# A change to a kernel

A Trainium2 kernel in raw Bass. Each change is traced through the code before it is run; then its result is given, and at the end why.

## The inputs

From the reference program:

~~~python
kernel_name = 'mk_xattn_seq_d2_seqx_r4_8c29da'
~~~

The reference program's inputs, by name, type and shape:

~~~text
x: float32 [2, 512, 320]
ctx_768: float32 [2, 1024, 192]
L0_xattn_w_q: float32 [320, 320]
L0_xattn_w_k: float32 [192, 320]
L0_xattn_w_v: float32 [192, 320]
L0_xattn_w_k_dis: float32 [192, 320]
L0_xattn_w_v_dis: float32 [192, 320]
L0_xattn_w_out: float32 [320, 320]
L0_xattn_b_out: float32 [320]
L1_xattn_Wq: float32 [320, 320]
L1_xattn_Wk: float32 [192, 320]
L1_xattn_Wv: float32 [192, 320]
L1_xattn_Wo: float32 [320, 320]
L1_xattn_bo: float32 [320]
~~~

## The kernel

This version passes the check below. Parts that the changes do not touch are left out, as marked.

~~~python
import concourse.bass as bass
import numpy as np
from concourse import mybir
from contextlib import ExitStack
ALU = mybir.AluOpType
ACT = mybir.ActivationFunctionType
AX = mybir.AxisListType
F32 = mybir.dt.float32
BF16 = mybir.dt.bfloat16
F32R = mybir.dt.float32r
def two_layer_cross_attention(nc, x, ctx_768, w_q0, w_k0, w_v0, w_kd0, w_vd0, w_out0, b_out0,
                              w_q1, w_k1, w_v1, w_o1, b_o1, out):
    B, SQ, DM = x.shape
    SK, DC = ctx_768.shape[1:]
    P = 128
    NT = B * SQ // P
    TB = NT // B
    NKT = SK // P
    H0, D0, NS, TOK = 8, 40, 3, 16
    SETS = (0, SK - TOK, TOK)
    KEY0 = NS * TOK
    COL0 = H0 * KEY0
    H1, D1, GH = 20, 16, 4
    GW = GH * D1
    GB = H1 // GH
    NG = B * GB
    CH = [(0, 128), (128, 128), (256, 64)]
    CC = [(0, 128), (128, 64)]
    HC = [(0, 3), (3, 3), (6, 2)]
    NPAIR = [(0, 0), (0, 1), (0, 2), (1, 0), (1, 1), (2, 0)]
    STK = len(NPAIR) * D1
    PB = 3
    BUF = 3
    LEAD = 12
    UNITS = GH * TB * 2
    MAX_BANK = [[0, 1, 0], [1, 0, 7, 1], [0, 7, 1, 0, 7], [1, 0, 7, 1], [0, 7, 1, 0], [1, 0, 1], [0, 1, 7, 0, 1], [7, 0, 1, 7]]
    PLACE = [sum(len(m) for m in MAX_BANK[:kt]) for kt in range(NKT)]
    KT_LEAD = PLACE.index(UNITS - LEAD)
    BANK_AT = sum(MAX_BANK, [])
    assert len(BANK_AT) == UNITS
    FREED_BY = []
    for at in range(UNITS):
        FREED_BY.append(next(d for d in range(1, UNITS + 1) if BANK_AT[at - d] == BANK_AT[at]))
    TAIL_BANK = (0, 1, 3, 4)
    k_parts = nc.dram_tensor("k_parts", [3, B * DM, SK], BF16, kind="Internal").ap()
    q_parts = nc.dram_tensor("q_parts", [3, B * DM, SQ], BF16, kind="Internal").ap()
    with ExitStack() as ctx:
        def sb(name, shape, dt=F32):
            return ctx.enter_context(nc.sbuf_tensor(name, shape, dt))
        def passing(*tensors):
            with ExitStack() as place:
                return [place.enter_context(nc.sbuf_tensor(name, shape, F32)) for name, shape in tensors]
        def sem(name):
            return ctx.enter_context(nc.semaphore(name))
# ... lines 55 to 83 left out
        U = sb("U", [P, B, 3, DM])
# ... lines 85 to 88 left out
        (wo1,) = passing(("wo1", [P, 3, DM]))
        parts = sb("parts", [P, PB, 3, 512], BF16)
        rest = sb("rest", [P, 2, 512])
        x0Tl, wq0h, wq0l = passing(("x0Tl", [P, 2, B * SQ]), ("wq0h", [P, 3, DM]), ("wq0l", [P, 3, DM]))
        _, cTl = passing(("KS_first_buffers", [P, (BUF - 1) * GH * SK // 2]), ("cTl", [P, 1, B * SK]))
        KS = sb("KS", [P, BUF, GH, SK], BF16)
        QS = sb("QS", [P, BUF, GH, SQ], BF16)
        q0T = QS[:, :, :, :].rearrange("p a b c -> p (a b c)").bitcast(F32).rearrange(
            "p (c t) -> p c t", c=3)
        V = sb("V", [P, NG, NKT, GW])
        VS = sb("VS", [P, BUF, NKT, GH, 2 * D1])
        vs = VS[:, :, :, :, :].rearrange("p a k h d -> p (a k h d)")
        wk1, wv1 = (vs[:, n * 2 * DM:(n + 1) * 2 * DM].rearrange("p (c n) -> p c n", c=2) for n in range(2))
        wq1 = vs[:, 4 * DM:7 * DM].rearrange("p (c n) -> p c n", c=3)
        probs = sb("probs", [P, 4, 2, SQ])
        pr = probs[:, :, :, :].rearrange("p a b c -> p (a b c)")
        nk, nv = 3 * B * 3 * KEY0, 3 * B * COL0
        k0bd = pr[:, 0:nk].rearrange("p (c b n) -> p c b n", c=3, b=B)
        v0bd = pr[:, nk:nk + nv].rearrange("p (c b n) -> p c b n", c=3, b=B)
        pT = pr[:, nk + nv:nk + nv + 2 * COL0].rearrange("p (r n) -> p r n", r=2)
        o_rec = sb("o_rec", [P, TB * GH])
        mx = sb("mx", [P, BUF, UNITS])
        neg = sb("neg", [P, TB * GH])
        neg_r = sb("neg_r", [P, TB * GH])
        one = sb("one", [P, TB * GH])
        neg_p = sb("neg_p", [P, 3, GH, TB], BF16)
        mT = sb("mT", [3 * GH, SQ], BF16)
        ps = ctx.enter_context(nc.psum_tensor("ps", [P, 8, 512], F32))
        x_in = [sem(f"x_in{b}") for b in range(B)]
        c_in = [sem(f"c_in{b}") for b in range(B)]
        wq0_in, wkv0_in, wout0_in = sem("wq0_in"), sem("wkv0_in"), sem("wout0_in")
        wq1_in, wk1_in, wv1_in, wo1_in, bias_in = sem("wq1_in"), sem("wk1_in"), sem("wv1_in"), sem("wo1_in"), sem("bias_in")
        id_step, id_ready, mask_step, mask_ready = sem("id_step"), sem("id_ready"), sem("mask_step"), sem("mask_ready")
        zero_ready, ones_ready = sem("zero_ready"), sem("ones_ready")
        xT_mm, x_high, x_low = sem("xT_mm"), sem("x_high"), sem("x_low")
        cT_mm, cT_copied = sem("cT_mm"), sem("cT_copied")
        q0_mm, q0_copied = sem("q0_mm"), sem("q0_copied")
        tok_copied = sem("tok_copied")
        kv0_mm, k0bd_made, v0bd_made = sem("kv0_mm"), sem("k0bd_made"), sem("v0bd_made")
        u_mm, u_copied = sem("u_mm"), sem("u_copied")
        s0_mm, max0_done, sub0_done = sem("s0_mm"), sem("max0_done"), sem("sub0_done")
        exp0_done, sum0_done, rec0_done, norm0_done = sem("exp0_done"), sem("sum0_done"), sem("rec0_done"), sem("norm0_done")
        pT_mm, pT_copied = sem("pT_mm"), sem("pT_copied")
        xb_done, x1_mm, x1_added = sem("xb_done"), sem("x1_mm"), sem("x1_added")
        x1T_mm, x1T_copied, x1b_done = sem("x1T_mm"), sem("x1T_copied"), sem("x1b_done")
        cT_low, x1T_low, w_high, w_low = sem("cT_low"), sem("x1T_low"), sem("w_high"), sem("w_low")
        proj_mm, v_copied = sem("proj_mm"), sem("v_copied")
        hi_done, rest_done, mid_done, lo_done = sem("hi_done"), sem("rest_done"), sem("mid_done"), sem("lo_done")
        stored = [sem(f"stored{k}") for k in range(B * 9)]
        stack_in = [sem(f"stack_in{j}") for j in range(BUF)]
        v_staged, max_mm, max_done = sem("v_staged"), sem("max_mm"), sem("max_done")
        neg_made, neg_step, neg_done, mT_mm, turned_read, m_in = sem("neg_made"), sem("neg_step"), sem("neg_done"), sem("mT_mm"), sem("turned_read"), sem("m_in")
        s_mm, exp_done, pv_mm = sem("s_mm"), sem("exp_done"), sem("pv_mm")
        o_copied, oT_mm, o_rec_done, o_norm = sem("o_copied"), sem("oT_mm"), sem("o_rec_done"), sem("o_norm")
        fT_mm, fT_copied, fT_low, fin_mm, fin_added, out_done = sem("fT_mm"), sem("fT_copied"), sem("fT_low"), sem("fin_mm"), sem("fin_added"), sem("out_done")
        k_units = [[("k", b, c, h) for c in range(3) for h in range(2)] for b in range(B)]
        v_units = [[("v", b, t) for t in range(NKT)] for b in range(B)]
        q_units = [[("q", b, c) for c in range(3)] for b in range(B)]
        STEPS = NT + 4
        k0, k1, v0 = k_units[0], k_units[1], v_units[0]
        plan = [k0[0:1] + v0[0:1], k0[1:2] + v0[1:2], k0[2:3] + v0[2:3], k0[3:4], k0[4:5], k0[5:6], [], [], q_units[0], v0[3:4] + k1[0:1], v0[4:5], v0[5:6]]
        assert len(plan) == STEPS
        late = v0[6:] + k1[1:] + q_units[1] + v_units[1]
        ahead_units = [(0, u) for u in range(UNITS)] + [(1, u) for u in range(LEAD)]
        in_step = {STEPS - 2: 0, STEPS - 1: 3}
        step_units, done = {}, 0
        for step, count in in_step.items():
            step_units[step] = ahead_units[done:done + count]
            done += count
        AHEAD_BANK = [n % 2 for n in range(done)] + [TAIL_BANK[n % len(TAIL_BANK)] for n in range(len(ahead_units) - done)]
        BANK_BEFORE = [max([m for m in range(n) if AHEAD_BANK[m] == AHEAD_BANK[n]], default=None) for n in range(len(ahead_units))]
        tail = []
        for n, u in enumerate(late):
            count = {"k": 2, "q": 4, "v": 3}[u[0]]
            tail.append((u, ahead_units[done:done + count]))
            done += count
        assert done >= len(ahead_units)
        TURN = 2 + next(n for n, (_, units) in enumerate(tail) if (0, UNITS - 1) in units)
        assert TURN < len(tail)
        f_tail = sum(len(step) for step in plan)
        order = [u for step in plan for u in step] + late
        split_no = {u: k for k, u in enumerate(u for u in order if u[0] != "v")}
        PROJ = (5, 6, 7)
        block = ctx.enter_context(nc.Block())
        def group_index(g):
            return g if isinstance(g, int) else g.with_bounds(min_val=0, max_val=NG - 1)
        def xT_bank(u):
            return u if u < 3 else u + 1
        def q0_bank(w):
            return (w + 3 if w < 3 else w + 6) % 4
        split_weights = [(wq0, wq0h, wq0l, 2, wq0_in), (wk1, wk1h, wk1l, 1, wk1_in), (wv1, wv1h, wv1l, 1, wv1_in), (wq1, wq1h, wq1l, 2, wq1_in),
                         (wo1, wo1h, wo1l, 2, wo1_in)]
        def products(w_cols, wh, wl, x_cols, xh, xl):
            whole = wh.shape[1] - 1
            rows = CH[2][1]
            pairs = []
            for k in range(whole):
                pairs += [(wh[:, k, w_cols], xh[:, k, x_cols]), (wh[:, k, w_cols], xl[:, k, x_cols]), (wl[:, k, w_cols], xh[:, k, x_cols])]
            pairs += [(wh[:, whole, w_cols], xh[:, whole, x_cols]), (wl[0:rows, whole, w_cols], xh[0:rows, whole, x_cols])]
            return [(a.bitcast(F32R), b.bitcast(F32R)) for a, b in pairs]
        def outputs_over_sums(g, o):
            dst = attn[:, :, bass.ds(group_index(g), 1), :].rearrange("p q o (h d) -> p q (o h) d", d=D1)
            o = o.rearrange("p (m c) -> p m c", c=2 * D1)[:, :, 0:D1].rearrange("p (q h) d -> p q h d", q=TB)
            return dst, o, o_rec[:, :].rearrange("p (q h) -> p q h", q=TB).unsqueeze(3).to_broadcast([P, TB, GH, D1])
        def load_weight(eng, dst, w, rows, s):
            whole, rest = w.shape[0] // rows, w.shape[0] % rows
            eng.dma_start(dst[0:rows, 0:whole, :], w[0:whole * rows, :].rearrange("(c p) n -> p c n", p=rows)).then_inc(s, 16)
            eng.dma_start(dst[0:rest, whole, :], w[whole * rows:, :]).then_inc(s, 16)
        @block.sync
        def _(sp):
            xv = x.rearrange("b (t p) n -> b p t n", p=P)
            for b in range(B):
                sp.dma_start(xs[:, b * TB:(b + 1) * TB, :], xv[b]).then_inc(x_in[b], 16)
            load_weight(sp, wv0, w_v0, P, wkv0_in)
            load_weight(sp, wvd0, w_vd0, P, wkv0_in)
            load_weight(sp, wout0, w_out0, HC[0][1] * D0, wout0_in)
            for dst, b in ((bias0, b_out0), (bias1, b_o1)):
                sp.dma_start(dst[:, :], b.partition_broadcast(P)).then_inc(bias_in, 16)
            load_weight(sp, wq1, w_q1, P, wq1_in)
            load_weight(sp, wo1, w_o1, P, wo1_in)
            def store(u):
                k = split_no[u]
                sp.wait_ge(lo_done, k + 1)
                r = k % PB
                if u[0] == "q":
                    r0, n = CH[u[2]]
                    dst = q_parts[:, u[1] * DM + r0:u[1] * DM + r0 + n, :].rearrange("a r n -> r a n")
                    sp.dma_start(dst, parts[0:n, r, :, :]).then_inc(stored[k], 16)
                else:
                    r0, n = CH[u[2]]
                    dst = k_parts[:, u[1] * DM + r0:u[1] * DM + r0 + n, u[3] * 512:u[3] * 512 + 512].rearrange("a r n -> r a n")
                    sp.dma_start(dst, parts[0:n, r, :, :]).then_inc(stored[k], 16)
            def load(g, j, stack, scratch, parts_of):
                for n, a in enumerate(parts_of):
                    v = scratch[a, bass.ds(group_index(g) * GW, GW), :].rearrange("(h d) n -> d h n", d=D1)
                    sp.dma_start(stack[n * D1:n * D1 + D1, j, :, :], v).then_inc(stack_in[j], 16)
            def load_k(g, j):
                load(g, j, KS, k_parts, [pk for _, pk in NPAIR])
            def load_q(g, j):
                load(g, j, QS, q_parts, [pq for pq, _ in NPAIR])
            def scratch_written(units):
                for u in units:
                    sp.wait_ge(stored[split_no[u]], 16)
            for u in k_units[0]:
                store(u)
            scratch_written(k_units[0])
            load_k(0, 0)
            load_k(1, 1)
            store(q_units[0][0])
            store(q_units[0][1])
            scratch_written(q_units[0][0:1])
            sp.wait_ge(s0_mm, NT)
            load_q(0, 0)
            for u in q_units[0][2:]:
                store(u)
            for n, u in enumerate(k_units[1] + q_units[1]):
                if n == PB:
                    load_q(1, 1)
                store(u)
            scratch_written(q_units[0][1:] + k_units[1] + q_units[1])
            def max_rows(g, j):
                sp.wait_ge(turned_read, 2 * g if not isinstance(g, int) or g else 1)
                sp.dma_start(QS[STK:STK + 3, j, :, :], mT[:, :]).then_inc(m_in, 16)
# ... lines 252 to 270 left out
        def _(pool):
            def diagonal(m, done):
                pool.affine_select(out=m, in_=m, compare_op=ALU.not_equal, fill=1.0, base=0,
                                   pattern=[[-1, P]], channel_multiplier=1).then_inc(done, 1)
            pool.memset(ident_f[:, :], 0.0).then_inc(id_step, 1)
            pool.memset(ident_b[:, :], 0.0).then_inc(id_step, 1)
            pool.memset(mask_k[:, :], 1.0).then_inc(mask_step, 1)
            pool.wait_ge(id_step, 2)
            diagonal(ident_f[:, :], id_ready)
            diagonal(ident_b[:, :], id_ready)
            mk = mask_k[:, :].rearrange("p (h k) -> p h k", h=3)
            mv = mask_v[:, :].rearrange("p (h k) -> p h k", h=3)
            pool.wait_ge(mask_step, 1)
            pool.affine_select(out=mk, in_=mk, compare_op=ALU.is_ge, fill=0.0, base=0,
                               pattern=[[-D0, 3], [0, KEY0]], channel_multiplier=1).then_inc(mask_step, 1)
            pool.wait_ge(mask_step, 2)
            pool.affine_select(out=mk, in_=mk, compare_op=ALU.is_ge, fill=0.0, base=D0 - 1,
                               pattern=[[D0, 3], [0, KEY0]], channel_multiplier=-1).then_inc(mask_step, 1)
            pool.wait_ge(mask_step, 3)
            pool.tensor_scalar(mask_v[:, :], mask_k[:, :], 0.5, None, ALU.mult).then_inc(mask_step, 1)
            pool.wait_ge(mask_step, 4)
            pool.tensor_scalar(mv[:, :, TOK:2 * TOK], mk[:, :, TOK:2 * TOK], 1.0, None, ALU.mult).then_inc(mask_ready, 1)
            pool.memset(v0bd, 0.0).then_inc(zero_ready, 1)
            pair_of_ones = float(np.array([0x3F803F80], np.uint32).view(np.float32)[0])
            pool.memset(one[:, :], 1.0).then_inc(ones_ready, 1)
            for b in range(B):
                pool.wait_ge(x_in[b], 16)
                pool.wait_ge(xT_mm, 3 * b + 3)
                pool.wait_ge(bias_in, 32)
                xb = xs[:, b * TB:(b + 1) * TB, :]
                pool.tensor_tensor(xb, xb, bias0[:, :].unsqueeze(1).to_broadcast([P, TB, DM]), ALU.add).then_inc(xb_done, 1)
            pool.wait_ge(w_low, 2 * len(split_weights))
            pool.memset(VS[:, :, :, :, :], 1.0).then_inc(ones_ready, 1)
            pool.wait_ge(q0_mm, 3 * B)
            pool.wait_ge(mask_ready, 1)
            pool.wait_ge(zero_ready, 1)
            pool.wait_ge(xb_done, B)
            pool.wait_ge(ones_ready, 2)
            pool.memset(KS[STK:STK + 3, 0:BUF - 1, :, :].rearrange("p a b c -> p (a b c)").bitcast(F32), pair_of_ones).then_inc(ones_ready, 1)
            pool.wait_ge(ones_ready, 3)
            def split(u):
                if u[0] == "v":
                    return
                k = split_no[u]
                n = CH[u[2]][1]
                pool.wait_ge(mid_done, k + 1)
                pool.tensor_tensor(parts[0:n, k % PB, 2, :], rest[0:n, k % 2, :], parts[0:n, k % PB, 1, :],
                                   ALU.subtract).then_inc(lo_done, 1)
            for s in range(STEPS):
                if 1 <= s <= NT:
                    t = s - 1
                    pool.wait_ge(rec0_done, t + 1)
                    e = d0[:, t % 3, :].rearrange("p (g k) -> p g k", k=TOK)
                    rb = rec0[:, t % 2, :].unsqueeze(2).to_broadcast([P, H0 * NS, TOK])
                    pool.tensor_tensor(e, e, rb, ALU.mult).then_inc(norm0_done, 1)
                for u in plan[s - 1] if s else []:
                    split(u)
                if 4 <= s < NT + 4:
                    t = s - 4
                    pool.wait_ge(x1T_mm, t + 1)
                    pool.tensor_tensor(xs[:, t, :], xs[:, t, :], bias1[:, :], ALU.add).then_inc(x1b_done, 1)
            for u in plan[-1]:
                split(u)
            def stage_v(g, j):
                src = V[:, bass.ds(group_index(g), 1), :, :].rearrange("p o k (h d) -> p (o k) h d", h=GH)
                pool.tensor_copy(VS[:, j, :, :, 0:D1], src).then_inc(v_staged, 1)
            def neg_parts(g):
                pool.wait_ge(neg_made, g + 1)
                pool.wait_ge(mT_mm, g)
                pv = [neg_p[:, a, :, :].rearrange("p h q -> p (h q)") for a in range(3)]
                pool.tensor_tensor(pv[0], neg[:, :], one[:, :], ALU.mult).then_inc(neg_step, 1)
                pool.wait_ge(neg_step, g * 3 + 1)
                pool.tensor_tensor(neg_r[:, :], neg[:, :], pv[0], ALU.subtract).then_inc(neg_step, 1)
                pool.wait_ge(neg_step, g * 3 + 2)
                pool.tensor_tensor(pv[1], neg_r[:, :], one[:, :], ALU.mult).then_inc(neg_step, 1)
                pool.wait_ge(neg_step, g * 3 + 3)
                pool.tensor_tensor(pv[2], neg_r[:, :], pv[1], ALU.subtract).then_inc(neg_done, 1)
            def divide(g):
                pool.wait_ge(o_rec_done, g + 1)
                pool.tensor_tensor(*outputs_over_sums(g, o_turned[:, :]), ALU.mult).then_inc(o_norm, 1)
            pool.wait_ge(ones_ready, 3)
            for u, _ in tail:
                split(u)
            neg_parts(0)
            pool.wait_ge(v_copied, B * NKT)
            stage_v(0, 0)
            pool.wait_ge(v_staged, 1)
            pool.memset(KS[STK:STK + 3, BUF - 1, :, :].rearrange("p b c -> p (b c)").bitcast(F32), pair_of_ones).then_inc(ones_ready, 1)
            pool.wait_ge(ones_ready, 4)
            with pool.Fori(0, NG // BUF) as i:
# ... lines 361 to 372 left out
        def _(act):
# ... lines 374 to 377 left out
            def copy_q0(b, c0, c1):
                for c in range(c0, c1):
                    w = 3 * b + c
                    n = HC[c][1] * D0
                    act.wait_ge(q0_mm, w + 1)
                    act.copy(q0T[0:n, c, b * SQ:(b + 1) * SQ], ps[0:n, q0_bank(w), :]).then_inc(q0_copied, 1)
            def copy_context(v):
                qd, c = v // 2, v % 2
                n = CC[c][1]
                act.wait_ge(cT_mm, v + 1)
                act.copy(cT[0:n, c, qd * 512:qd * 512 + 512].bitcast(F32R), ps[0:n, 4 + v % 4, :]).then_inc(cT_copied, 1)
            def weight_high(w, high, low, whole, w_in):
                n = CH[2][1]
                act.wait_ge(w_in, 32)
                act.copy(high[:, 0:whole, :].bitcast(F32R), w[:, 0:whole, :]).then_inc(w_high, 1)
                act.copy(high[0:n, whole, :].bitcast(F32R), w[0:n, whole, :]).then_inc(w_high, 1)
                act.copy(high[n:2 * n, whole, :].bitcast(F32R), w[0:n, whole, :]).then_inc(w_high, 1)
            def x_transposed(b):
                for c, (_, n) in enumerate(CH):
                    act.wait_ge(xT_mm, 3 * b + c + 1)
                    act.copy(x0T[0:n, c, b * SQ:(b + 1) * SQ].bitcast(F32R), ps[0:n, xT_bank(3 * b + c), :]).then_inc(x_high, 1)
            x_transposed(0)
            weight_high(*split_weights[0])
            x_transposed(1)
            load_weight(act, wk0, w_k0, P, wkv0_in)
            load_weight(act, wkd0, w_kd0, P, wkv0_in)
            load_weight(act, wk1, w_k1, P, wk1_in)
            load_weight(act, wv1, w_v1, P, wv1_in)
            copy_q0(0, 0, 3)
            for v in range(4):
                copy_context(v)
            copy_q0(1, 0, 1)
            for v in range(4, 8):
                copy_context(v)
            for w in split_weights[1:]:
                weight_high(*w)
            copy_q0(1, 1, 3)
            for y in range(3 * B):
                b, k = y // 3, y % 3
                act.wait_ge(u_mm, y + 1)
                act.copy(U[:, b, k, :], ps[:, 6 + y % 2, 0:DM]).then_inc(u_copied, 1)
            behind = []
            def second_part():
                while behind:
                    k, n = behind.pop(0)
                    act.wait_ge(rest_done, k + 1)
                    act.copy(parts[0:n, k % PB, 1, :], rest[0:n, k % 2, :]).then_inc(mid_done, 1)
            def take(u, f):
                if len(behind) == 2 or f >= f_tail:
                    second_part()
                act.wait_ge(proj_mm, f + 1)
                if u[0] == "v":
                    g0 = u[1] * GB
                    act.copy(V[:, g0:g0 + GB, u[2], :], ps[:, PROJ[f % 3], 0:DM].rearrange("p (g n) -> p g n", g=GB)).then_inc(v_copied, 1)
                    return
                k = split_no[u]
                n = CH[u[2]][1]
                if k >= PB:
                    act.wait_ge(stored[k - PB], 16)
                act.copy(parts[0:n, k % PB, 0, :], ps[0:n, PROJ[f % 3], :]).then_inc(hi_done, 1)
                behind.append((k, n))
            def mT_copy(g, bank=7):
                act.wait_ge(mT_mm, g + 1)
                if not isinstance(g, int):
                    act.wait_ge(m_in, g * 16)
                act.copy(mT[:, :], ps[:, bank, :].bitcast(BF16)[0:3 * GH, 0:SQ]).then_inc(turned_read, 1)
            f = 0
            for s in range(STEPS):
                if s < NT:
                    act.wait_ge(sub0_done, s + 1)
                    act.activation(d0[:, s % 3, :], d0[:, s % 3, :], ACT.Exp, scale=float(D0) ** -0.5).then_inc(exp0_done, 1)
                second_part()
                if 2 <= s < NT + 2:
                    t = s - 2
                    act.wait_ge(pT_mm, t + 1)
                    if t >= 2:
                        act.wait_ge(x1_mm, t - 1)
                    act.copy(pT[:, t % 2, :], ps[:, 2, 0:COL0]).then_inc(pT_copied, 1)
                if 4 <= s < NT + 4:
                    t = s - 4
                    act.wait_ge(x1T_mm, t + 1)
                    act.copy(xT[:, 0:2, t * P:(t + 1) * P].bitcast(F32R), ps[:, 4, 0:2 * P].rearrange("p (c n) -> p c n", c=2)).then_inc(x1T_copied, 1)
                    act.copy(xT[0:64, 2, t * P:(t + 1) * P].bitcast(F32R), ps[0:64, 4, 2 * P:3 * P]).then_inc(x1T_copied, 1)
                for u in plan[s]:
                    take(u, f)
                    f += 1
            for n, (u, _) in enumerate(tail):
                take(u, f)
                f += 1
                if n == TURN:
                    mT_copy(0, 2)
            def exp_pair(g, kt, p):
                n = g * 16 + (2 * kt + p)
                act.wait_ge(s_mm, n + 1)
                if kt >= 2:
                    act.wait_ge(pv_mm, g * NKT + (kt - 1))
                act.activation(probs[:, (2 * kt + p) % 4, :, :], ps[:, 2 + 2 * p:4 + 2 * p, :], ACT.Exp,
                               scale=float(D1) ** -0.5).then_inc(exp_done, 1)
            def copy_o(g):
                act.wait_ge(pv_mm, g * NKT + NKT)
                act.copy(o_raw[:, :], ps[:, 6, :]).then_inc(o_copied, 1)
            def copy_turned(g):
                act.wait_ge(oT_mm, g + 1)
                act.copy(o_turned[:, :], ps[:, 7, :]).then_inc(turned_read, 1)
            def copy_final(t):
                act.wait_ge(fT_mm, t + 1)
                if t >= 2:
                    act.wait_ge(fin_mm, t - 1)
                bk = 0 if t < TB else 2 + t % 2
                act.copy(oT[:, t % 2, 0:2, :].bitcast(F32R), ps[:, bk, 0:2 * P].rearrange("p (c n) -> p c n", c=2)).then_inc(fT_copied, 1)
                act.copy(oT[0:64, t % 2, 2, :].bitcast(F32R), ps[0:64, bk, 2 * P:3 * P]).then_inc(fT_copied, 1)
            def group(g, j, i, last):
                for kt in range(NKT):
# ... lines 491 to 526 left out
        def _(dve):
            def x_transposed(b):
                for c, (_, n) in enumerate(CH):
                    cols = slice(b * SQ, (b + 1) * SQ)
                    low = x0Tl[:, c, cols] if c < 2 else x0T[n:2 * n, 2, cols]
                    dve.wait_ge(x_high, 3 * b + c + 1)
                    dve.tensor_tensor(low.bitcast(F32R), ps[0:n, xT_bank(3 * b + c), :], x0T[0:n, c, cols], ALU.subtract).then_inc(x_low, 1)
            def weight_low(m):
                w, high, low, whole, _ = split_weights[m]
                n = CH[2][1]
                dve.wait_ge(w_high, 3 * m + 3)
                dve.tensor_tensor(low[:, 0:whole, :].bitcast(F32R), w[:, 0:whole, :], high[:, 0:whole, :], ALU.subtract).then_inc(w_low, 1)
                dve.tensor_tensor(low[0:n, whole, :].bitcast(F32R), w[0:n, whole, :], high[0:n, whole, :], ALU.subtract).then_inc(w_low, 1)
            x_transposed(0)
            weight_low(0)
            x_transposed(1)
            for v in range(8):
                qd, c = v // 2, v % 2
                n = CC[c][1]
                b, first = qd // 2, qd % 2 * 512
                bank = ps[0:n, 4 + v % 4, :]
                dve.wait_ge(cT_copied, v + 1)
                for st, t0 in enumerate(SETS):
                    if first <= t0 < first + 512:
                        dve.tensor_copy(tokT[0:n, c, b, st, :], bank[:, t0 - first:t0 - first + TOK]).then_inc(tok_copied, 1)
                low = cTl[:, 0, qd * 512:qd * 512 + 512] if c == 0 else cT[n:2 * n, 1, qd * 512:qd * 512 + 512]
                dve.tensor_tensor(low.bitcast(F32R), bank, cT[0:n, c, qd * 512:qd * 512 + 512], ALU.subtract).then_inc(cT_low, 1)
            for m in range(1, len(split_weights)):
                weight_low(m)
            dve.wait_ge(mask_ready, 1)
            for kv, (bank, made, mask) in enumerate(((4, k0bd_made, mask_k), (5, v0bd_made, mask_v))):
                dve.wait_ge(kv0_mm, kv + 1)
                if kv:
                    dve.wait_ge(zero_ready, 1)
                for c, (h0, nh) in enumerate(HC):
                    n = nh * D0
                    src = ps[0:n, bank, c * B * KEY0:(c + 1) * B * KEY0].rearrange("p (b k) -> p b k", b=B)
                    dst = v0bd[0:n, c, :, h0 * KEY0:(h0 + nh) * KEY0] if kv else k0bd[0:n, c, :, 0:nh * KEY0]
                    dve.tensor_tensor(dst.rearrange("p b (h k) -> p b h k", h=nh),
                                      src.unsqueeze(2).to_broadcast([n, B, nh, KEY0]),
                                      mask[0:n, 0:nh * KEY0].rearrange("p (h k) -> p h k", h=nh).unsqueeze(1).to_broadcast([n, B, nh, KEY0]),
                                      ALU.mult).then_inc(made, 1)
            def leave_rest(u, f):
                if u[0] == "v":
                    return
                k = split_no[u]
                n = CH[u[2]][1]
                dve.wait_ge(hi_done, k + 1)
                if k >= 2:
                    dve.wait_ge(lo_done, k - 1)
                dve.tensor_tensor(rest[0:n, k % 2, :], ps[0:n, PROJ[f % 3], :], parts[0:n, k % PB, 0, :],
                                  ALU.subtract).then_inc(rest_done, 1)
            def maximum(g, j, u, bank):
                n = g * UNITS + u
                dve.wait_ge(max_mm, n + 1)
                dve.tensor_reduce(mx[:, j, u:u + 1], ps[:, bank, :], AX.X, ALU.max).then_inc(max_done, 1)
            def negate(g, j):
                dve.wait_ge(max_done, g * UNITS + UNITS)
                dve.wait_ge(neg_done, g)
                dve.tensor_reduce(neg[:, :], mx[:, j, :].rearrange("p (m h) -> p m h", h=2), AX.X, ALU.max,
                                  negate=True).then_inc(neg_made, 1)
            f = 0
            for s in range(STEPS):
                if s < NT:
                    sc = ps[:, s % 2, 0:COL0].rearrange("p (g k) -> p g k", k=TOK)
                    dve.wait_ge(s0_mm, s + 1)
                    dve.tensor_reduce(max0[:, s % 2, :], sc, AX.X, ALU.max).then_inc(max0_done, 1)
                    dve.wait_ge(max0_done, s + 1)
                    if s >= 3:
                        dve.wait_ge(pT_mm, s - 2)
                    dve.tensor_tensor(d0[:, s % 3, :].rearrange("p (g k) -> p g k", k=TOK), sc,
                                      max0[:, s % 2, :].unsqueeze(2).to_broadcast([P, H0 * NS, TOK]),
                                      ALU.subtract).then_inc(sub0_done, 1)
                if 1 <= s <= NT:
                    t = s - 1
                    dve.wait_ge(exp0_done, t + 1)
                    dve.tensor_reduce(sum0[:, t % 2, :], d0[:, t % 3, :].rearrange("p (g k) -> p g k", k=TOK),
                                      AX.X, ALU.add).then_inc(sum0_done, 1)
                    dve.wait_ge(sum0_done, t + 1)
                    if t >= 2:
                        dve.wait_ge(norm0_done, t - 1)
                    dve.reciprocal(rec0[:, t % 2, :], sum0[:, t % 2, :]).then_inc(rec0_done, 1)
                for u in (plan[0], [])[s] if s < 2 else plan[s - 1]:
                    leave_rest(u, f)
                    f += 1
                if 3 <= s < NT + 3:
                    t = s - 3
                    dve.wait_ge(x1_mm, t + 1)
                    dve.wait_ge(xb_done, t // TB + 1)
                    dve.tensor_tensor(xs[:, t, :], ps[:, 3, 0:DM], xs[:, t, :], ALU.add).then_inc(x1_added, 1)
                if 4 <= s < NT + 4:
                    t = s - 4
                    cols = slice(t * P, (t + 1) * P)
                    dve.wait_ge(x1T_copied, 2 * t + 2)
                    dve.tensor_tensor(xTl[:, :, cols].bitcast(F32R), ps[:, 4, 0:2 * P].rearrange("p (c n) -> p c n", c=2),
                                      xT[:, 0:2, cols], ALU.subtract).then_inc(x1T_low, 1)
                    dve.tensor_tensor(xT[64:P, 2, cols].bitcast(F32R), ps[0:64, 4, 2 * P:3 * P], xT[0:64, 2, cols],
                                      ALU.subtract).then_inc(x1T_low, 1)
                for g, m in step_units.get(s, []):
                    maximum(g, g, m, AHEAD_BANK[m])
            for u in plan[-1]:
                leave_rest(u, f)
                f += 1
            def invert_sums(g, o, read):
                dve.wait_ge(*read)
                dve.reciprocal(o_rec[:, :], o.rearrange("p (m c) -> p m c", c=2 * D1)[:, :, D1]).then_inc(o_rec_done, 1)
# ... lines 633 to 643 left out
                    def maxima():
                        for n, bank in enumerate(MAX_BANK[kt]):
                            maximum(g + ahead - j, ahead % BUF, (PLACE[kt] + n + LEAD) % UNITS, bank)
# ... lines 647 to 663 left out
            def final_low(t):
                bank = ps[:, 0 if t < TB else 2 + t % 2, :]
                dve.wait_ge(fT_copied, 2 * t + 2)
                dve.tensor_tensor(oTl[:, t % 2, :, :].bitcast(F32R), bank[:, 0:2 * P].rearrange("p (c n) -> p c n", c=2),
                                  oT[:, t % 2, 0:2, :], ALU.subtract).then_inc(fT_low, 1)
                dve.tensor_tensor(oT[64:P, t % 2, 2, :].bitcast(F32R), bank[0:64, 2 * P:3 * P], oT[0:64, t % 2, 2, :],
                                  ALU.subtract).then_inc(fT_low, 1)
            def final(t):
                dve.wait_ge(fin_mm, t + 1)
                dve.wait_ge(x1b_done, t + 1)
                bk = 1 if t < TB else 4 + t % 2
                dve.tensor_tensor(xs[:, t, :], ps[:, bk, 0:DM], xs[:, t, :], ALU.add).then_inc(fin_added, 1)
# ... lines 676 to 690 left out
        def _(pe):
            def mm_chain(dst, pairs, s=None):
                for n, (l, r) in enumerate(pairs):
                    m = pe.matmul(dst, l, r, start=(n == 0), stop=(n == len(pairs) - 1))
                if s is not None:
                    m.then_inc(s, 1)
                return m
            pe.wait_ge(id_ready, 1)
            def turn_x(b):
                pe.wait_ge(x_in[b], 16)
                for c, (r0, n) in enumerate(CH):
                    u = 3 * b + c
                    for k in range(TB):
                        m = pe.transpose(ps[0:n, xT_bank(u), k * P:(k + 1) * P], xs[:, b * TB + k, r0:r0 + n], ident_f[:, :])
                    m.then_inc(xT_mm, 1)
            def queries0(b, c0, c1):
                pe.wait_ge(w_low, 2)
                pe.wait_ge(x_low, 3 * b + 3)
                if b:
                    pe.wait_ge(q0_copied, 3)
                for c in range(c0, c1):
                    h0, nh = HC[c]
                    mm_chain(ps[0:nh * D0, q0_bank(3 * b + c), :],
                             products(slice(h0 * D0, (h0 + nh) * D0), wq0h, wq0l, slice(b * SQ, (b + 1) * SQ), x0T, x0Tl), q0_mm)
            turn_x(0)
            turn_x(1)
            queries0(0, 0, 3)
            pe.wait_ge(x_low, 3 * B)
            def turn_context(v):
                qd, c = v // 2, v % 2
                r0, n = CC[c]
                pe.wait_ge(c_in[qd // 2], 16)
                if v >= 4:
                    pe.wait_ge(cT_low, v - 3)
                for k in range(4):
                    m = pe.transpose(ps[0:n, 4 + v % 4, k * P:(k + 1) * P], cs[:, qd * 4 + k, r0:r0 + n], ident_f[:, :])
                m.then_inc(cT_mm, 1)
            for v in range(4):
                turn_context(v)
            queries0(1, 0, 1)
            for v in range(4, 8):
                turn_context(v)
            queries0(1, 1, 3)
            pe.wait_ge(tok_copied, 2 * B * NS)
            pe.wait_ge(wkv0_in, 16 * 8)
            for kv, (dis, anat) in enumerate(((wkd0, wk0), (wvd0, wv0))):
                for c, (h0, nh) in enumerate(HC):
                    dst = ps[0:nh * D0, 4 + kv, c * B * KEY0:(c + 1) * B * KEY0].rearrange("p (b s k) -> p b s k", b=B, s=NS)
                    for w, s0, s1 in ((dis, 0, 2), (anat, 2, 3)):
                        m = mm_chain(dst[:, :, s0:s1, :],
                                     [(w[0:n, k, h0 * D0:(h0 + nh) * D0], tokT[0:n, k, :, s0:s1, :]) for k, (_, n) in enumerate(CC)])
                m.then_inc(kv0_mm, 1)
            pe.wait_ge(v0bd_made, 3)
            pe.wait_ge(wout0_in, 32)
            for y in range(3 * B):
                b, k = y // 3, y % 3
                if y >= 2:
                    pe.wait_ge(u_copied, y - 1)
                cs_in = [c for c, (h0, nh) in enumerate(HC) if h0 * KEY0 < (k + 1) * P and (h0 + nh) * KEY0 > k * P]
                mm_chain(ps[:, 6 + y % 2, 0:DM],
                         [(v0bd[0:HC[c][1] * D0, c, b, k * P:(k + 1) * P], wout0[0:HC[c][1] * D0, c, :]) for c in cs_in], u_mm)
            pe.wait_ge(q0_copied, 3 * B)
            pe.wait_ge(k0bd_made, 3)
            def evacuated(u):
                if u[0] == "v":
                    pe.wait_ge(v_copied, u[1] * NKT + u[2] + 1)
                else:
                    pe.wait_ge(rest_done, split_no[u] + 1)
            def project(u, f):
                bank = PROJ[f % 3]
                pe.wait_ge(w_low, 2 * len(split_weights))
                pe.wait_ge(cT_low, 8)
                if f >= 3:
                    evacuated(order[f - 3])
                if u[0] == "k":
                    _, b, c, h = u
                    r0, n = CH[c]
                    keys = slice(b * SK + h * 512, b * SK + h * 512 + 512)
                    mm_chain(ps[0:n, bank, :], products(slice(r0, r0 + n), wk1h, wk1l, keys, cT, cTl), proj_mm)
                elif u[0] == "v":
                    _, b, t = u
                    pairs = products(slice(0, DM), wv1h, wv1l, slice(b * SK + t * P, b * SK + (t + 1) * P), cT, cTl)
                    mm_chain(ps[:, bank, 0:DM], [(x_part, w_part) for w_part, x_part in pairs], proj_mm)
                else:
                    _, b, c = u
                    r0, n = CH[c]
                    pe.wait_ge(x1T_low, 2 * TB * (b + 1))
                    mm_chain(ps[0:n, bank, :], products(slice(r0, r0 + n), wq1h, wq1l, slice(b * SQ, (b + 1) * SQ), xT, xTl), proj_mm)
            def max_scores(j, u, bank):
                h, qt, half = u // (2 * TB), u // 2 % TB, u % 2
                pe.matmul(ps[:, bank, :], QS[0:STK, j, h, qt * P:(qt + 1) * P], KS[0:STK, j, h, half * 512:half * 512 + 512],
                          start=True, stop=True).then_inc(max_mm, 1)
            per_load = 16 * 2 * len(NPAIR)
            def max_ahead(units):
                for g, m in units:
                    k = g * UNITS + m
                    if k == 0:
                        pe.wait_ge(sub0_done, NT)
                    if m == 0:
                        pe.wait_ge(stack_in[g], per_load)
                    if k == AHEAD_BANK.index(3):
                        pe.wait_ge(x1_added, NT)
                    if k == AHEAD_BANK.index(4):
                        pe.wait_ge(x1T_low, 2 * NT)
                    if BANK_BEFORE[k] is not None:
                        pe.wait_ge(max_done, BANK_BEFORE[k] + 1)
                    max_scores(g, m, AHEAD_BANK[k])
            f = 0
            for s in range(STEPS):
                if s < NT:
                    if s >= 2:
                        pe.wait_ge(sub0_done, s - 1)
# ... lines 803 to 829 left out
                if s == 0:
                    pe.wait_ge(u_copied, 3 * B)
                for u in plan[s]:
                    project(u, f)
                    f += 1
                max_ahead(step_units.get(s, []))
            def neg_rows(g, bank=7):
                pe.wait_ge(neg_done, g + 1)
                for qt in range(TB):
                    m = pe.transpose(ps[:, bank, :].bitcast(BF16)[0:3 * GH, qt * P:(qt + 1) * P], neg_p[:, :, :, qt], ident_b[:, :])
                m.then_inc(mT_mm, 1)
            def scores(g, j, kt, p, n=None):
                n = g * 16 + (2 * kt + p)
                if not isinstance(n, int) or n >= 2:
                    pe.wait_ge(exp_done, n - 1)
                for h in (2 * p, 2 * p + 1):
                    m = pe.matmul(ps[:, 2 + h, :], KS[0:STK + 3, j, h, kt * P:(kt + 1) * P], QS[0:STK + 3, j, h, :],
                                  start=True, stop=True)
                m.then_inc(s_mm, 1)
            def values(g, j, kt):
                pe.wait_ge(exp_done, g * 16 + (2 * kt + 2))
                for h in range(GH):
                    m = pe.matmul(ps[2 * D1 * h:2 * D1 * (h + 1), 6, :], VS[:, j, kt, h, :],
                                  probs[:, (2 * kt + h // 2) % 4, h % 2, :], start=(kt == 0), stop=(kt == NKT - 1))
                m.then_inc(pv_mm, 1)
            def turn_o(g):
                pe.wait_ge(o_copied, g)
                if isinstance(g, int) and g == NG:
                    pe.wait_ge(turned_read, 2 * g - 1)
                elif isinstance(g, int):
                    pe.wait_ge(turned_read, 2 * g)
                else:
                    pe.wait_ge(turned_read, 2 * g)
                    pe.wait_ge(max_done, g * UNITS + UNITS + LEAD)
                for qt in range(TB):
                    m = pe.transpose(ps[:, 7, qt * P:(qt + 1) * P], o_raw[:, qt * P:(qt + 1) * P], ident_f[:, :])
                m.then_inc(oT_mm, 1)
# ... lines 867 to 881 left out
            def final_mm(t):
                pe.wait_ge(fT_low, 2 * t + 2)
                if t < TB:
                    if t >= 1:
                        pe.wait_ge(fin_added, t)
                else:
                    pe.wait_ge(fin_added, t - 1)
                bk = 1 if t < TB else 4 + t % 2
                mm_chain(ps[:, bk, 0:DM], [(x_part, w_part) for w_part, x_part in
                                                products(slice(0, DM), wo1h, wo1l, slice(0, P), oT[:, t % 2, :, :], oTl[:, t % 2, :, :])], fin_mm)
            def group(g, j, i, last):
                for kt in range(NKT):
                    ahead = j + (2 if kt >= KT_LEAD else 1)
                    gg, jj = g + ahead - j, ahead % BUF
                    def maxima(n0, n1):
                        if last or n0 == n1:
                            return
                        if n0 == 0 and kt in (0, KT_LEAD):
                            pe.wait_ge(stack_in[jj], (i + ahead // BUF + 1) * per_load)
# ... lines 901 to 908 left out
                    def maxima_if(n0, n1):
                        if last or n0 == n1 or kt < KT_LEAD or j < BUF - 1:
                            maxima(n0, n1)
                        else:
                            with pe.If(i < NG // BUF - 1):
                                maxima(n0, n1)
# ... lines 915 to 917 left out
                    elif not last:
# ... lines 919 to 921 left out
                        scores(g + 1, (j + 1) % BUF, 0, 0)
                    count = len(MAX_BANK[kt])
                    late_from = min(3, count - 1)
                    maxima_if(2, late_from)
                    if kt < NKT - 1:
# ... lines 927 to 929 left out
                    if kt == 0:
# ... lines 931 to 935 left out
                        pe.wait_ge(v_staged, g + 1)
                    maxima_if(late_from, count)
                    if kt == KT_LEAD and not last:
                        neg_rows(g + 1)
# ... lines 940 to 969 left out
_INS = ['x', 'ctx_768', 'L0_xattn_w_q', 'L0_xattn_w_k', 'L0_xattn_w_v', 'L0_xattn_w_k_dis', 'L0_xattn_w_v_dis',
        'L0_xattn_w_out', 'L0_xattn_b_out', 'L1_xattn_Wq', 'L1_xattn_Wk', 'L1_xattn_Wv', 'L1_xattn_Wo', 'L1_xattn_bo']
_OUTS = [((2, 512, 320), 'float32')]
def kernel(**inputs):
# ... lines 974 to 979 left out
    for name in _INS:
        a = _np.ascontiguousarray(inputs[name])
        arrays[f"in_{name}_dram"] = a
        args.append(nc.dram_tensor(f"in_{name}_dram", a.shape, _mybir.dt.from_np(a.dtype), kind="ExternalInput").ap())
    for i, (shape, dtype) in enumerate(_OUTS):
        dt = _mybir.dt.from_np(_np.dtype(dtype))
        args.append(nc.dram_tensor(f"out_{i}_dram", shape, dt, kind="ExternalOutput").ap())
    two_layer_cross_attention(nc, *args)
    r = _run(nc, [arrays], core_ids=[0])
    got = tuple(r.results[0][f"out_{i}_dram"] for i in range(len(_OUTS)))
    return got[0]
~~~

## The check

Each version is built for the chip and then run in the instruction-level simulator with its race detector on. The run must end, and the outputs must be finite and agree with the reference within bounds. A version can fail by a data race, a semaphore race, a deadlock, NaN or inf, wrong values, a read of memory that it has not written, or a refusal by the build. The simulator fills memory that was never written with NaN and refuses most reads of bytes that still belong to an earlier tile.

## Change 1, to the kernel above

~~~diff
--- before.py
+++ after.py
@@ -133,7 +133,7 @@
         x1T_mm, x1T_copied, x1b_done = sem("x1T_mm"), sem("x1T_copied"), sem("x1b_done")
         cT_low, x1T_low, w_high, w_low = sem("cT_low"), sem("x1T_low"), sem("w_high"), sem("w_low")
         proj_mm, v_copied = sem("proj_mm"), sem("v_copied")
-        hi_done, rest_done, mid_done, lo_done = sem("hi_done"), sem("rest_done"), sem("mid_done"), sem("lo_done")
+        whole_copied, hi_done, rest_done, mid_done, lo_done = sem("whole_copied"), sem("hi_done"), sem("rest_done"), sem("mid_done"), sem("lo_done")
         stored = [sem(f"stored{k}") for k in range(B * 9)]
         stack_in = [sem(f"stack_in{j}") for j in range(BUF)]
         v_staged, max_mm, max_done = sem("v_staged"), sem("max_mm"), sem("max_done")
@@ -148,7 +148,7 @@
         k0, k1, v0 = k_units[0], k_units[1], v_units[0]
         plan = [k0[0:1] + v0[0:1], k0[1:2] + v0[1:2], k0[2:3] + v0[2:3], k0[3:4], k0[4:5], k0[5:6], [], [], q_units[0], v0[3:4] + k1[0:1], v0[4:5], v0[5:6]]
         assert len(plan) == STEPS
-        late = v0[6:] + k1[1:] + q_units[1] + v_units[1]
+        late = [u for t in zip(k1[1:] + q_units[1], v0[6:] + v_units[1]) for u in t] + v_units[1][6:]
         ahead_units = [(0, u) for u in range(UNITS)] + [(1, u) for u in range(LEAD)]
         in_step = {STEPS - 2: 0, STEPS - 1: 3}
         step_units, done = {}, 0
@@ -159,7 +159,7 @@
         BANK_BEFORE = [max([m for m in range(n) if AHEAD_BANK[m] == AHEAD_BANK[n]], default=None) for n in range(len(ahead_units))]
         tail = []
         for n, u in enumerate(late):
-            count = {"k": 2, "q": 4, "v": 3}[u[0]]
+            count = {"k": 3, "q": 3, "v": 3}[u[0]]
             tail.append((u, ahead_units[done:done + count]))
             done += count
         assert done >= len(ahead_units)
@@ -168,6 +168,7 @@
         f_tail = sum(len(step) for step in plan)
         order = [u for step in plan for u in step] + late
         split_no = {u: k for k, u in enumerate(u for u in order if u[0] != "v")}
+        k_tail = sum(u[0] != "v" for step in plan for u in step)
         PROJ = (5, 6, 7)
         block = ctx.enter_context(nc.Block())
         def group_index(g):
@@ -313,6 +314,9 @@
                     return
                 k = split_no[u]
                 n = CH[u[2]][1]
+                if k >= k_tail:
+                    pool.wait_ge(whole_copied, k - k_tail + 1)
+                    pool.tensor_tensor(rest[0:n, k % 2, :], rest[0:n, k % 2, :], parts[0:n, k % PB, 0, :], ALU.subtract).then_inc(rest_done, 1)
                 pool.wait_ge(mid_done, k + 1)
                 pool.tensor_tensor(parts[0:n, k % PB, 2, :], rest[0:n, k % 2, :], parts[0:n, k % PB, 1, :],
                                    ALU.subtract).then_inc(lo_done, 1)
@@ -435,6 +439,9 @@
                 if k >= PB:
                     act.wait_ge(stored[k - PB], 16)
                 act.copy(parts[0:n, k % PB, 0, :], ps[0:n, PROJ[f % 3], :]).then_inc(hi_done, 1)
+                if k >= k_tail:
+                    act.wait_ge(lo_done, k - 1)
+                    act.copy(rest[0:n, k % 2, :], ps[0:n, PROJ[f % 3], :]).then_inc(whole_copied, 1)
                 behind.append((k, n))
             def mT_copy(g, bank=7):
                 act.wait_ge(mT_mm, g + 1)
@@ -571,6 +578,8 @@
                     return
                 k = split_no[u]
                 n = CH[u[2]][1]
+                if k >= k_tail:
+                    return
                 dve.wait_ge(hi_done, k + 1)
                 if k >= 2:
                     dve.wait_ge(lo_done, k - 1)
@@ -755,7 +764,11 @@
                 if u[0] == "v":
                     pe.wait_ge(v_copied, u[1] * NKT + u[2] + 1)
                 else:
-                    pe.wait_ge(rest_done, split_no[u] + 1)
+                    k = split_no[u]
+                    if k < k_tail:
+                        pe.wait_ge(rest_done, k + 1)
+                    else:
+                        pe.wait_ge(whole_copied, k - k_tail + 1)
             def project(u, f):
                 bank = PROJ[f % 3]
                 pe.wait_ge(w_low, 2 * len(split_weights))
~~~

### Trace

1. The hunks, in order.
 - Semaphore `whole_copied` is added.
 - `late` now alternates k/q units with v units.
 - The count of maxima per tail unit becomes 3 for every kind. This changes `tail` and `TURN`.
 - `k_tail` counts the split units inside `plan`.
 - Pool `split`: for `k >= k_tail` it subtracts in place in `rest[.., k % 2, ..]` and increments `rest_done`.
 - ACT `take`: for `k >= k_tail` it makes a second copy of the PSUM bank into `rest`, after `lo_done >= k - 1`, and increments `whole_copied`.
 - DVE `leave_rest` returns early for those units.
 - PE `evacuated` waits on `whole_copied` for those units.

2. Constants. B=2, SQ=512, TB=4, NT=8, NKT=8, UNITS=4·4·2=32 and STEPS=12. The plan holds k0 (6), q_units[0] (3) and k1[0] (1), so `k_tail`=10. The late k/q units are k1[1:] (5) and q_units[1] (3), which take k=10..17. The late v units are v0[6:] (2) and v_units[1] (8), 10 in all. The zip makes 8 pairs and uses v0[6], v0[7] and v1[0..5]. The appended `v_units[1][6:]` supplies the last two, so there are 18 entries with none lost or doubled. k/q units sit at n=0,2,...,14 and v units at n=1,3,...,15,16,17.

3. Do counts tied to order survive? Among k/q units the order is unchanged, so `split_no` and the SP store order agree (k1[0]=9, k1[1]=10, ..., q1[2]=17). V order is v0[6], v0[7], v1[0].., so `v_copied >= u[1]*NKT + u[2] + 1` still names the right copy. This closes.

4. Is `rest_done` now a counter that two engines can mix? DVE increments it for k=0..9, Pool for k=10..17. Pool's first increment waits for `whole_copied >= 1`. ACT reaches that copy in `take` with f >= f_tail, where `second_part()` runs first and waits for `rest_done >= k+1` up to k=9, which is 10. All DVE increments have therefore landed before Pool's first. Closed by `if len(behind) == 2 or f >= f_tail`.

5. Slot reuse of `rest`. For k=10, ACT waits `lo_done >= 9`, so Pool has finished k=8, the previous user of slot 0. For k=17, `lo_done >= 16` covers k=15 in slot 1. The readers of the old bytes are ACT's own mid copy and Pool's low subtraction, and Pool's subtraction waited on `mid_done`. This closes.

6. Pool's new subtraction reads `parts[.., 0, ..]`, written by the ACT copy just before the one that raises `whole_copied`. The Trainium skill's PSUM page gives ScalarE a strict FIFO queue. The same printed code lets PE overwrite a context bank on `cT_low` although earlier DVE token copies read it, which relies on the same property. Pool reads only SBUF here, so its lack of a PSUM port does not matter. Its second subtraction reads its own in-place result. The wait on `mid_done` sits behind ACT's wait on `rest_done`, so that read is ordered.

7. Bank release. PE at f waits for the unit at f-3. For a late k unit, `whole_copied >= k-9` follows ACT's second and last read of the bank. DVE no longer reads the bank. No PSUM access is left unordered.

8. Does the local ACT/Pool handshake loop? For k=11, ACT first runs `second_part` for k=10: it waits `rest_done >= 11`, which Pool raises after `whole_copied >= 1`, already given. ACT then gives `mid_done`, and Pool gives `lo_done` 11. After that ACT needs `lo_done >= 10` and `stored[8]`. The handshake itself makes progress.

9. Now `TURN`. The steps take `done` to 3 before the tail. With 3 per unit, entry n takes ahead units 3+3n to 5+3n. Unit (0, 31) is index 31, which falls in n=9 (30, 31, 32). So `TURN` = 11, and both asserts hold (11 < 18, and 3+54 = 57 >= 44). Before the change the counts gave 3+6+10+12 = 31 after n=9, so (0, 31) fell in n=10 and `TURN` was 12. All k/q units then had n <= 9, before `TURN`.

10. What does ACT do at `n == TURN`? After `take` of n=11 it runs `mT_copy(0, 2)`, whose first line is `act.wait_ge(mT_mm, g + 1)`, that is `mT_mm >= 1`. `mT_mm` is incremented by `neg_rows`, which begins with `pe.wait_ge(neg_done, g + 1)`. `neg_done` is incremented by the last line of Pool's `neg_parts(0)`.

11. Where does Pool run `neg_parts(0)`? The printed text is `for u, _ in tail: split(u)` followed by `neg_parts(0)`. Pool must therefore finish every tail split first, the ones at n=12 (k=16) and n=14 (k=17) included.

12. Can Pool finish k=16 while ACT stands after n=11? ACT has taken k/q units at n=0,2,4,6,8,10, which are k=10..15, so `whole_copied` is 6. Pool's split of k=16 waits for `whole_copied >= 16-10+1 = 7`. Only `take` at n=12 gives the seventh, and ACT stands before it. The cycle is: ACT waits for `mT_mm`, PE for `neg_done`, Pool for `whole_copied` 7, and ACT is the only source of that.

13. Could another increment break the cycle? `whole_copied` has one incrementing line, and `neg_parts` is called for group 0 only after the split loop. The PE and DVE tail loops are left out, but their placement of `neg_rows(0)` cannot supply `neg_done`. Pool's own program order fixes that. Before the change the last split sat at n=9 and ACT's `second_part` for it ran at n=10, ahead of `TURN` 12, so no cycle existed.

14. Weighing. The new buffer and semaphore accesses in steps 4 to 8 close. The interleaving moves two splits past the point where ACT waits for group 0's turned maxima, and this holds on every schedule. The forecast is a hang in the tail, before the group loop.

Verdict before the run: it deadlocks (chance of passing: 3 in 100).

### Result

The version deadlocked.

~~~text
DeadlockException: Deadlock detected!
simulate(): machine quiescent with 23 timeline(s) still parked — deadlock:
  core 0 I-131: parked on SemWait { wait: SyncWait { sync_type: semaphore, id: 156, ant_name: Some("lo_done"), wait_mode: sem_ge_imm, wait_value: Some(17), wait_reg: None }, receive_overhead_ns: 0 }
  core 0 I-1613: parked on SemWait { wait: SyncWait { sync_type: semaphore, id: 179, ant_name: Some("max_mm"), wait_mode: sem_ge_imm, wait_value: Some(40), wait_reg: None }, receive_overhead_ns: 7 }
  core 0 I-2777: parked on SemWait { wait: SyncWait { sync_type: semaphore, id: 183, ant_name: Some("neg_done"), wait_mode: sem_ge_imm, wait_value: Some(1), wait_reg: None }, receive_overhead_ns: 29 }
[cut]
~~~

## Trying a fix

Step 12 found it. `lo_done` 17 is SP's store of k=16, `max_mm` 40 DVE's thirteenth-entry maximum, `neg_done` 1 PE's `neg_rows(0)`; ACT's and Pool's lines fall in the cut. Pool must run `neg_parts(0)` before splits that ACT feeds only after `TURN`; moving `TURN` later would depend on left-out PE code.

~~~diff
--- before.py
+++ after.py
@@ -354,7 +354,8 @@
                 pool.tensor_tensor(*outputs_over_sums(g, o_turned[:, :]), ALU.mult).then_inc(o_norm, 1)
             pool.wait_ge(ones_ready, 3)
-            for u, _ in tail:
+            for n, (u, _) in enumerate(tail):
+                if n == TURN:
+                    neg_parts(0)
                 split(u)
-            neg_parts(0)
             pool.wait_ge(v_copied, B * NKT)
             stage_v(0, 0)
~~~

Before n=11 Pool needs only splits through k=15; ACT supplies the last `mid_done` in `take` of n=11, ahead of `mT_copy`. Then `neg_done` frees PE and ACT, and k=16 and 17 follow. DVE's left-out `negate(0, 0)` likely needs only maxima through index 31, already issued. `stage_v` and the last memset keep their places. The remaining risk is an access fault in the `rest` handoff of k=16 and 17 or the left-out tail code, which the deadlock hid. Chance of passing: 86 in 100.

The patched version passed the check.

The pass confirms that calling `neg_parts(0)` before the split at `n == TURN` cures the deadlock, with the change kept whole; the patched version was not run on a chip. It gives up some freedom: Pool's splits of k=16 and k=17 now queue behind group 0's parts. The SP, DVE and PE readings and `negate(0, 0)`'s place rest partly on left-out lines. The pass does not isolate the `rest` handoff or the new counts.

## Why change 1 failed

The rule comes from the code: everything that Pool must finish before `neg_parts(0)` must be served by ACT before it waits for `mT_mm`. The old order of `late` protected this, since all tail k/q units stood before `TURN`. Removing `whole_copied` alone would not help: Pool would then wait for `mid_done` 17 (not run).

A chip would hang too. The cycle is plain semaphore waits, and the Trainium skill's page on debugging hangs names unsatisfiable waits as a cause.

The trace in hindsight. Steps 9 to 12 decided it, with step 11's order in Pool as the key; that order is the one the patched version changes. Two closing details are false.

Step 4: "`second_part()` runs first and waits for `rest_done >= k+1` up to k=9". k=9 is taken at s=9 and drained by the unconditional `second_part()` at s=10, so `behind` is empty at the tail. The ordering still holds.

Step 8: "For k=11, ACT first runs `second_part` for k=10". The v unit at n=1 has already drained k=10.

Step 6 rests completion order on a strict FIFO queue, and neither run settles that for a chip.

To carry over. When a work list shared by several engines is reordered, recompute every index derived from it. At each blocking call placed by such an index, check that what it waits for does not need another engine to finish list entries that the blocked engine serves only after the call.
